# Retiming of the layer-1 GRU epilogue steps on TensorE, ScalarE and VectorE across the two blocks that carry them

A Trainium2 kernel in raw Bass, reviewed for correctness before it was run.

## The reference

~~~python
import numpy as np
import jax
import jax.numpy as jnp
def _softmax(x, axis=-1):
    return jax.nn.softmax(x, axis=axis)
def _gelu(x):
    return jax.nn.gelu(x, approximate=True)
def _silu(x):
    return jax.nn.silu(x)
def _sigmoid(x):
    return jax.nn.sigmoid(x)
def _layernorm(x, axis=-1, eps=1e-05):
    m = jnp.mean(x, axis=axis, keepdims=True)
    v = jnp.var(x, axis=axis, keepdims=True)
    return (x - m) / jnp.sqrt(v + eps)
def _scatter_add(tgt, idx, src, axis=0):
    return tgt.at[idx].add(src)
def _segment_sum(src, seg, n):
    return jax.ops.segment_sum(src, seg, n)
kernel_name = 'mk_adj_resnorm_d2_adj_r2_b7542e'
def setup_inputs(seed: int=0):
    np.random.seed(seed)
    _w = jnp.asarray
    def _rec_inputs():
        import jax
        import jax.numpy as jnp
        _gk = jax.random.key(seed)
        x = -0.000929 + 1 * jax.random.normal(jax.random.fold_in(_gk, 1), (8192, 128), jnp.float32)
        _w = (1.0 + jnp.arange(8192, dtype=jnp.float32)) ** (-0.5)
        _w = _w / _w.mean()
        _pij = jnp.clip(0.000488281 * _w[:, None] * _w[None, :], 0.0, 1.0)
        _a = jax.random.uniform(jax.random.fold_in(_gk, 2), (8192, 8192)) < _pij
        _a = jnp.logical_or(_a, jnp.eye(8192, dtype=bool))
        _af = _a.astype(jnp.float32)
        _af = _af * jax.random.uniform(jax.random.fold_in(_gk, 3), (8192, 8192), jnp.float32, 0.05, 1)
        adj = _af
        return (x, adj)
    x, adj = _rec_inputs()
    def _L0_gnn_setup():
        import jax, jax.numpy as jnp
        import numpy as np
        EPS = 1e-06
        key = jax.random.key(seed)
        k1, k2, k3 = jax.random.split(key, 3)
        N, F_IN, F_OUT = (4096, 128, 128)
        x = jax.random.normal(k1, (N, F_IN), dtype=jnp.float32)
        adj = jax.random.uniform(k2, (N, N), dtype=jnp.float32)
        stdv = 1.0 / np.sqrt(F_OUT)
        weight = jax.random.uniform(k3, (F_IN, F_OUT), dtype=jnp.float32, minval=-stdv, maxval=stdv)
        return {'x': x, 'adj': adj, 'weight': weight}
    _L0_gnn_all = _L0_gnn_setup()
    _L0_gnn_in = {k: v for k, v in _L0_gnn_all.items() if k in ('weight',)}
    del _L0_gnn_all
    def _L1_gnn_setup():
        import jax, jax.numpy as jnp
        import numpy as np
        N, DIM = (8192, 128)
        def _gru_cell(x, h, W_ih, W_hh, b_ih, b_hh):
            gi = x @ W_ih.T + b_ih
            gh = h @ W_hh.T + b_hh
            i_r, i_z, i_n = jnp.split(gi, 3, axis=-1)
            h_r, h_z, h_n = jnp.split(gh, 3, axis=-1)
            r = jax.nn.sigmoid(i_r + h_r)
            z = jax.nn.sigmoid(i_z + h_z)
            n = jnp.tanh(i_n + r * h_n)
            return (1.0 - z) * n + z * h
        key = jax.random.key(seed)
        ks = jax.random.split(key, 8)
        states = jax.random.normal(ks[0], (N, DIM), dtype=jnp.float32)
        adj = jax.random.uniform(ks[1], (N, N), dtype=jnp.float32)
        s = 1.0 / np.sqrt(DIM)
        W_msg = jax.random.uniform(ks[2], (DIM, DIM), minval=-s, maxval=s, dtype=jnp.float32)
        b_msg = jax.random.uniform(ks[3], (DIM,), minval=-s, maxval=s, dtype=jnp.float32)
        W_ih = jax.random.uniform(ks[4], (3 * DIM, DIM), minval=-s, maxval=s, dtype=jnp.float32)
        W_hh = jax.random.uniform(ks[5], (3 * DIM, DIM), minval=-s, maxval=s, dtype=jnp.float32)
        b_ih = jax.random.uniform(ks[6], (3 * DIM,), minval=-s, maxval=s, dtype=jnp.float32)
        b_hh = jax.random.uniform(ks[7], (3 * DIM,), minval=-s, maxval=s, dtype=jnp.float32)
        return {'states': states, 'adj': adj, 'W_msg': W_msg, 'b_msg': b_msg, 'W_ih': W_ih, 'W_hh': W_hh, 'b_ih': b_ih, 'b_hh': b_hh}
    _L1_gnn_all = _L1_gnn_setup()
    _L1_gnn_in = {k: v for k, v in _L1_gnn_all.items() if k in ('W_msg', 'b_msg', 'W_ih', 'W_hh', 'b_ih', 'b_hh')}
    del _L1_gnn_all
    return {'x': x, 'adj': adj, 'L0_gnn_weight': _L0_gnn_in['weight'], 'L1_gnn_W_msg': _L1_gnn_in['W_msg'], 'L1_gnn_b_msg': _L1_gnn_in['b_msg'], 'L1_gnn_W_ih': _L1_gnn_in['W_ih'], 'L1_gnn_W_hh': _L1_gnn_in['W_hh'], 'L1_gnn_b_ih': _L1_gnn_in['b_ih'], 'L1_gnn_b_hh': _L1_gnn_in['b_hh']}
def reference(x, adj, L0_gnn_weight, L1_gnn_W_msg, L1_gnn_b_msg, L1_gnn_W_ih, L1_gnn_W_hh, L1_gnn_b_ih, L1_gnn_b_hh):
    import jax
    import jax.numpy as jnp
    def _L0_gnn_ref(x, adj, weight):
        import jax, jax.numpy as jnp
        import numpy as np
        EPS = 1e-06
        N = adj.shape[0]
        a_tilde = adj + jnp.eye(N, dtype=adj.dtype)
        d_inv_sqrt = jax.lax.rsqrt(jnp.sum(adj, axis=1) + EPS)
        adj_norm = d_inv_sqrt[:, None] * a_tilde * d_inv_sqrt[None, :]
        support = x @ weight
        return adj_norm @ support
    def _L1_gnn_ref(states, adj, W_msg, b_msg, W_ih, W_hh, b_ih, b_hh):
        import jax, jax.numpy as jnp
        import numpy as np
        N, DIM = (8192, 128)
        def _gru_cell(x, h, W_ih, W_hh, b_ih, b_hh):
            gi = x @ W_ih.T + b_ih
            gh = h @ W_hh.T + b_hh
            i_r, i_z, i_n = jnp.split(gi, 3, axis=-1)
            h_r, h_z, h_n = jnp.split(gh, 3, axis=-1)
            r = jax.nn.sigmoid(i_r + h_r)
            z = jax.nn.sigmoid(i_z + h_z)
            n = jnp.tanh(i_n + r * h_n)
            return (1.0 - z) * n + z * h
        agg = adj @ states
        msg = jax.nn.relu(agg @ W_msg.T + b_msg)
        return _gru_cell(msg, states, W_ih, W_hh, b_ih, b_hh)
    x = _layernorm(x + _L0_gnn_ref(x, adj, L0_gnn_weight), axis=-1)
    x = _layernorm(x + _L1_gnn_ref(x, adj, L1_gnn_W_msg, L1_gnn_b_msg, L1_gnn_W_ih, L1_gnn_W_hh, L1_gnn_b_ih, L1_gnn_b_hh), axis=-1)
    return x
_drawn_inputs = setup_inputs
def setup_inputs(seed=0):
    import zlib
    import numpy as np
    out = dict(_drawn_inputs(seed))
    spreads = {}
    factors = {'L1_gnn_b_msg': 8.0, 'L1_gnn_b_ih': 3.22, 'L1_gnn_b_hh': 5.087}
    for name, (base, spread) in spreads.items():
        noise = np.random.default_rng([zlib.crc32(name.encode()), seed]).standard_normal(out[name].shape)
        drawn = base * np.exp(spread * noise) if base else spread * noise
        out[name] = jnp.asarray(drawn.astype(out[name].dtype))
    for name, factor in factors.items():
        out[name] = (out[name] * factor).astype(out[name].dtype)
    return out
~~~

## The kernel before

This version passed the check below.

Parts that the change does not touch are left out, as marked.

~~~python
import concourse.bass as bass
from concourse import mybir
from contextlib import ExitStack
class Tally:
    def __init__(self, eng, name, start=0):
        self.eng = eng
        self.reg = eng.alloc_register(name)
        eng.reg_mov(self.reg, start)
    def now(self):
        return self.eng.snap(self.reg)
    def add(self, n):
        self.eng.reg_add(self.reg, self.reg, n)
class Chain:
    def __init__(self, eng, sem, name):
        self.eng, self.sem, self.tally, self.k, self.base = eng, sem, Tally(eng, name), 0, None
    def begin(self):
        self.k, self.base = 0, self.tally.now()
    def link(self, ins, wait=None):
        ins.then_inc(self.sem, 1)
        self.k += 1
        if wait:
            wait(self.eng, self.sem, self.base + self.k)
# ... lines 23 to 26 left out
def gnn_resnorm_kernel(nc, adj_blocks, x_t, x, w0, wmsg_t, b_msg, wih_t, whh_t, b_ih, b_hh, out):
    f32, f32r = mybir.dt.float32, mybir.dt.float32r
    ALU, ACT = mybir.AluOpType, mybir.ActivationFunctionType
    D = 128
    N = x.shape[0]
    W = 1024
    NP = N // W
    NU = W // 128
    NS = NU // 2
    HALF = 512
    NB = HALF // 128
    RING1 = NP * (NP - 1)
    PROD1 = NP * (NP + 1) // 2
    LN_EPS, DEG_EPS = 1e-5, 1e-6
    BIAS = NU
# ... lines 42 to 44 left out
    with ctx:
        def sb(name, shape, dt=f32, at=ctx):
            return at.enter_context(nc.sbuf_tensor(name, shape, dt))
        def sem(name):
            return ctx.enter_context(nc.semaphore(name))
# ... lines 50 to 75 left out
        NW = len(weights)
# ... lines 77 to 92 left out
        bank = [ctx.enter_context(nc.psum_tensor(f"bank{i}", [128, HALF], f32)) for i in range(8)]
# ... lines 94 to 139 left out
        def part1(steps):
            return {q: s for q, s in steps.items() if q < NU}
        def part2(steps):
            return {q - NU: s for q, s in steps.items() if q >= NU}
        def tail(*epilogues):
            return [step for steps in epilogues for q in sorted(steps) for step in steps[q]]
        block = ctx.enter_context(nc.Block())
        @block.sync
# ... lines 148 to 207 left out
        def _(pe):
# ... lines 209 to 239 left out
                else:
                    if lower:
                        ring_product(0)
                    degrees()
                product1(c + P, diag, diag_in, P * 16 + 16)
                blocks1.add(P + 1)
            pe.wait_ge(consts, 2)
            pe.wait_ge(zeroed, 4)
            pe.wait_ge(weights_in, NW * 16)
            pe.matmul(acc0[0][:, 0:128], zeros[0:1, 0:128], zeros[0:1, 0:128], start=True, stop=True)\
              .then_inc(prod_done, BIAS)
            def support(P, s, first=False):
                pe.wait_ge(xt_in[s], P * 8 + (16 - 8 * s))
                if not first:
                    pe.wait_ge(supp_ready, P - 1)
                for b in range(NU):
                    mm = pe.matmul(supp[s][b // NB][:, (b % NB) * D:(b % NB + 1) * D],
                                   xt[:, s, b * 128:(b + 1) * 128], w0_s[:, :], start=True, stop=True)
                mm.then_inc(supp_done, 1)
            support(0, 0, True)
            support(1, 1, True)
            with pe.Fori(1, NP // 2) as i:
                support(i * 2, 0)
                support(i * 2 + 1, 1)
            panel1(0, 0)
            panel1(1, 1)
            with pe.Fori(2, NP) as P:
                panel1(P, 2)
            units = Tally(pe, "pe_units")
            def multiply(layers, begin, freed=None, steps={}):
                u = units.now()
                for q in range(NU):
                    pe.wait_ge(lo_ready, u + (q + 1))
                    for l in layers:
                        for h in range(2):
                            first = begin and q == 0
                            if first and freed:
                                freed(l, h)
                            cols = slice(h * HALF, (h + 1) * HALF)
                            acc = (acc0, acc1)[l][h][:, :]
                            pe.matmul(acc, f_parts[:, q % 4, 1, l, :], a_hi[:, q % 4, cols],
                                      start=first, stop=False, skip_group_check=True)
                            pe.matmul(acc, f_parts[:, q % 4, 1, l, :], a_lo[:, q % 4, cols],
                                      start=False, stop=False, skip_group_check=True)
                            pe.matmul(acc, f_parts[:, q % 4, 0, l, :], a_hi[:, q % 4, cols],
                                      start=False, stop=True, skip_group_check=True).then_inc(done[l][h], 1)
                    for step in steps.get(q, ()):
                        step()
                units.add(NU)
            def turn(h, p):
                pe.wait_ge(tall_ready[h], p + 1)
                if not isinstance(p, int) or p:
                    pe.wait_ge(turned_used[h], p)
                for b in range(NB):
                    t = pe.transpose(tr[h][:, b * 128:(b + 1) * 128], tall[:, h, b * 128:(b + 1) * 128], ident[:, :])
                t.then_inc(turned[h], 1)
            pe.wait_ge(feat0_ready, 2 * NP)
            turn(0, 0)
            turn(1, 0)
            pe.wait_ge(part_ready, 2 * NP)
            multiply((0, 1), True)
            with pe.Fori(0, NP - 2) as i:
                def freed2(l, h):
                    if l == 0:
                        pe.wait_ge(tall_ready[h], i + 2)
                    else:
                        pe.wait_ge(kept[h], i + 1)
                multiply((0, 1), True, freed2, {0: [lambda: turn(0, i + 1), lambda: turn(1, i + 1)]})
                with pe.Fori(0, i + 1) as k:
                    multiply((0, 1), False)
            def x1_step(h, p):
                pe.wait_ge(x1_ready, p * 2 + (h + 1))
                if h == 1:
                    pe.wait_ge(x1t_ready, p * 2 + 1)
                for b in range(NB):
                    t = pe.transpose(p_tr[:, b * 128:(b + 1) * 128], xin[:, h * NB + b, :], ident[:, :])
                t.then_inc(x1t_done, 1)
            def msg_step(P, h, p):
                wait_alone(pe, agg_ready[h], p + 1)
                pe.matmul(p_msg[:, :], wmsg_s[:, :], part[:, bass.ds(P * W + h * HALF, HALF)], start=True, stop=True)\
                  .then_inc(msg_done, 1)
            def gates_step(h, p):
                pe.wait_ge(msg_ready, p * 2 + (h + 1))
                pe.wait_ge(x1t_ready, p * 2 + (h + 1))
                if h == 1:
                    pe.wait_ge(npre_ready, p * 2 + 1)
                m, s = msgt[:, h, :], x1t[:, h, :]
                for g, bank_g in ((0, p_r), (1, p_z)):
                    pe.matmul(bank_g[:, :], wih_s[:, g * D:(g + 1) * D], m, start=True, stop=False)
                    pe.matmul(bank_g[:, :], whh_s[:, g * D:(g + 1) * D], s, start=False, stop=True)
                pe.matmul(p_in[:, :], wih_s[:, 2 * D:3 * D], m, start=True, stop=True)
                pe.matmul(p_hn[:, :], whh_s[:, 2 * D:3 * D], s, start=True, stop=True).then_inc(gates_done, 1)
            def rows_step(h, p):
                pe.wait_ge(sum_ready, p * 2 + (h + 1))
                pe.wait_ge((x1t_ready, msg_ready)[h], p * 2 + 2)
                for b in range(NB):
                    t = pe.transpose(p_rows[h][:, b * 128:(b + 1) * 128], tall[:, h, b * 128:(b + 1) * 128], ident[:, :])
                t.then_inc(rows_done, 1)
            def gru_steps(P, p):
                return {0: [lambda: x1_step(0, p), lambda: msg_step(P, 0, p)],
                        2: [lambda: gates_step(0, p), lambda: x1_step(1, p), lambda: msg_step(P, 1, p)],
                        4: [lambda: gates_step(1, p)], 6: [lambda: rows_step(0, p)], 9: [lambda: rows_step(1, p)]}
            def freed3(p):
                return lambda l, h: pe.wait_ge(agg_ready[h], p + 1)
            multiply((1,), True, lambda l, h: pe.wait_ge(kept[h], NP - 1),
                     {0: [lambda: turn(0, NP - 1)], 1: [lambda: turn(1, NP - 1)]})
            with pe.Fori(0, NP - 1) as k:
                multiply((1,), False)
            for h in range(2):
                pe.wait_ge(turned_used[h], NP)
            multiply((1,), True, freed3(0), part1(gru_steps(NP - 1, 0)))
            multiply((1,), True, freed3(1), part2(gru_steps(NP - 1, 0)))
            multiply((1,), False, None, part1(gru_steps(0, 1)))
            multiply((1,), False, None, part2(gru_steps(0, 1)))
            with pe.Fori(0, NP - 4) as k:
                multiply((1,), False)
            with pe.Fori(0, NP - 4) as i:
                steps = gru_steps(NP - 2 - i, i + 2)
                multiply((1,), True, freed3(i + 2), part1(steps))
                multiply((1,), False, None, part2(steps))
                with pe.Fori(0, NP - 4 - i) as k:
                    multiply((1,), False)
            multiply((1,), True, freed3(NP - 2), part1(gru_steps(2, NP - 2)))
            multiply((1,), False, None, part2(gru_steps(2, NP - 2)))
            for step in tail(gru_steps(1, NP - 1)):
                step()
        @block.scalar
        def _(act):
            blocks1 = Tally(act, "act_blocks1")
            for dst, src in weights:
                act.dma_start(dst, src).then_inc(weights_in, 16)
            def stage1(c, T):
                for q in range(NU):
                    act.wait_ge(prod_done, c * NU + (q - 4 + 1 + BIAS))
                    act.activation(feat_stage[:, q % 4, :], feat[:, bass.ds(T * NU + q, 1), 0, :]
                                   .rearrange("p o f -> p (o f)"), ACT.Copy).then_inc(staged, 1)
            def panel1(P, lower):
                c = blocks1.now()
                if lower:
                    act.wait_ge(feat0_ready, P * 2)
                    with act.Fori(0, P) as t:
                        stage1(c + t, t)
                act.wait_ge(feat0_ready, P * 2 + 2)
                stage1(c + P, P)
                act.wait_ge(prod_done, (c + P) * NU + (NU + BIAS))
                for h in range(2):
                    act.activation(part[:, bass.ds(P * W + h * HALF, HALF)], acc0[h][:, :], ACT.Copy)\
                       .then_inc(part_ready, 1)
                blocks1.add(P + 1)
            with act.Fori(0, NP // 2) as i:
                for s in range(2):
                    act.wait_ge(supp_done, i * 2 + (s + 1))
                    for h in range(2):
                        ins = act.activation(feat[:, bass.ds(i * (2 * NU) + (s * NU + h * NB), NB), 1, :],
                                             supp[s][h][:, :].rearrange("p (b f) -> p b f", b=NB), ACT.Copy)
                    ins.then_inc(supp_ready, 1)
            panel1(0, False)
            with act.Fori(1, NP) as P:
                panel1(P, True)
            units = Tally(act, "act_units", NU)
            def split_hi(T, sweep, first=False, steps={}):
                u = 0 if first else units.now()
                for q in range(NU):
                    if q % 2 == 0:
                        act.wait_ge(ring_in[q // 2], u * 2 + (RING1 + 1) * 16)
                    if q >= 4 or not first:
                        act.wait_ge(done[1][1], u + (q - 4 + 1))
                    act.activation(a_hi[:, q % 4, :], ring[:, q // 2, q % 2, :], ACT.Copy)
                    to = f_parts[:, q % 4, 1, :, :] if sweep == 2 else f_parts[:, q % 4, :, 1, :]
                    act.activation(to, feat[:, bass.ds(T * NU + q, 1), :, :]
                                   .rearrange("p o l f -> p (o l) f"), ACT.Copy).then_inc(hi_ready, 1)
                    for step in steps.get(q, ()):
                        step(u)
                if not first:
                    units.add(NU)
            def keep(P, h, p):
                def step(u):
                    act.wait_ge(done[1][h], u)
                    act.wait_ge(tall_ready[h], p + 1)
                    act.activation(part[:, bass.ds(P * W + h * HALF, HALF)], acc1[h][:, :], ACT.Copy)\
                       .then_inc(kept[h], 1)
                return step
            act.wait_ge(prod_done, PROD1 * NU + BIAS)
            act.wait_ge(feat1_ready, 2)
            split_hi(NP - 1, 2, first=True)
            with act.Fori(0, NP - 2) as i:
                split_hi(NP - 1, 2, steps={2: [keep(NP - 2 - i, 0, i + 1), keep(NP - 2 - i, 1, i + 1)]})
                act.wait_ge(feat1_ready, i * 2 + 4)
                with act.Fori(0, i + 1) as k:
                    split_hi(NP - 2 - k, 2)
            def x1t_step(h, p):
                def step(u):
                    act.wait_ge(x1t_done, p * 2 + (h + 1))
                    act.activation(x1t[:, h, :], p_tr[:, :], ACT.Copy).then_inc(x1t_ready, 1)
                    act.wait_ge(msg_done, p * 2 + (h + 1))
                    act.activation(msgt[:, h, :], p_msg[:, :], ACT.Relu, bias=bmsg_s[:, 0:1]).then_inc(msg_ready, 1)
                return step
            def rz_step(h, p):
                def step(u):
                    act.wait_ge(gates_done, p * 2 + (h + 1))
                    act.activation(gr[:, h, :], p_r[:, :], ACT.Sigmoid, bias=brz[:, 0:1])
                    act.activation(gz[:, h, :], p_z[:, :], ACT.Sigmoid, bias=brz[:, 1:2], scale=-1.0)\
                       .then_inc(rz_ready, 1)
                return step
            def n_step(h, p):
                def step(u):
                    act.wait_ge(npre_ready, p * 2 + (h + 1))
                    act.activation(gn[:, h, :], gn[:, h, :], ACT.Tanh, bias=bih_s[:, 2:3]).then_inc(n_ready, 1)
                return step
            def gru_steps(p):
                return {3: [x1t_step(0, p)], 5: [rz_step(0, p)], 6: [x1t_step(1, p)], 7: [n_step(0, p)],
                        8: [rz_step(1, p)], 10: [n_step(1, p)]}
            def round_step(T):
                def step(u):
                    act.activation(rounded.bitcast(f32r), feat[:, bass.ds(T * NU, NU), 1, :], ACT.Copy)\
                       .then_inc(x1_rounded, 1)
                return step
            def keep_hi_step(T, n):
                def step(u):
                    wait_alone(act, x1_lo_kept, n + 1)
                    act.activation(feat[:, bass.ds(T * NU, NU), 1, :], rounded, ACT.Copy).then_inc(x1_hi_kept, 1)
                return step
            round_step(NP - 1)(None)
            keep_hi_step(NP - 1, 0)(None)
            act.wait_ge(x1_hi_kept, 1)
            split_hi(NP - 1, 3, steps={2: [keep(0, 0, NP - 1), keep(0, 1, NP - 1)], 3: [round_step(NP - 2)],
                                       6: [keep_hi_step(NP - 2, 1)]})
            act.wait_ge(feat1_ready, 2 * NP)
            with act.Fori(0, NP - 2) as k:
                wait_alone(act, x1_hi_kept, k + 2)
                split_hi(NP - 2 - k, 3, steps={3: [round_step(NP - 3 - k)], 6: [keep_hi_step(NP - 3 - k, k + 2)]})
            act.wait_ge(x1_hi_kept, NP)
            split_hi(0, 3)
            split_hi(0, 3, steps=part1(gru_steps(0)))
            split_hi(NP - 2, 3, steps=part2(gru_steps(0)))
            split_hi(NP - 3, 3, steps=part1(gru_steps(1)))
            split_hi(NP - 4, 3, steps=part2(gru_steps(1)))
            with act.Fori(0, NP - 4) as k:
                split_hi(NP - 5 - k, 3)
            with act.Fori(0, NP - 4) as i:
                split_hi(NP - 3 - i, 3, steps=part1(gru_steps(i + 2)))
                split_hi(NP - 4 - i, 3, steps=part2(gru_steps(i + 2)))
                with act.Fori(i, NP - 4) as k:
                    split_hi(NP - 5 - k, 3)
            split_hi(1, 3, steps=part1(gru_steps(NP - 2)))
            split_hi(0, 3, steps=part2(gru_steps(NP - 2)))
            for step in tail(gru_steps(NP - 1)):
                step(None)
        @block.vector
        def _(dve):
            chain = Chain(dve, dve_chain, "dve_chain_at")
            dve.memset(zeros[:, :], 0.0)
            dve.memset(ones[:, :], 1.0).then_inc(zeroed, 2)
            dve.memset(eps_ln[:, :, :], LN_EPS).then_inc(zeroed, 1)
            dve.wait_ge(weights_in, NW * 16)
            dve.tensor_tensor(brz[:, 0:1], bih_s[:, 0:1], bhh_s[:, 0:1], ALU.add)
            dve.scalar_tensor_tensor(brz[:, 1:2], bih_s[:, 1:2], -1.0, bhh_s[:, 1:2], ALU.mult, ALU.subtract)\
               .then_inc(zeroed, 1)
            cs = colsum[:, :, :].rearrange("p u c -> p (u c)")
            def add_up(tile, sem_done, first=False):
                t = tile.rearrange("p u c -> p (u c)")
                if first:
                    dve.tensor_copy(cs, t).then_inc(sem_done, 1)
                else:
                    dve.tensor_tensor(cs, cs, t, ALU.add).then_inc(sem_done, 1)
            dve.memset(mhalf[:, :, :], -0.5).then_inc(sum_done, NS)
            def ring_sum(n, s, first=False):
                dve.wait_ge(ring_in[s], n * 16 + 16)
                if not first:
                    dve.wait_ge(sum_done, n * NS + (NS + s))
                add_up(ring[:, s], sum_done, first=first)
            def sums(n, blocks, diag_sums=None):
                with dve.Fori(0, blocks) as k:
                    if diag_sums is not None:
                        dve.wait_ge(dsum_done, diag_sums)
                    for s in range(NS):
                        ring_sum(n + k, s)
            def diag_sums(P, value):
                for s in range(NS):
                    dve.wait_ge(diag_in[s], P * 16 + 16)
                    if s == 0:
                        dve.wait_ge(sum_done, value)
                    else:
                        dve.wait_ge(dsum_done, P * NS + s)
                    add_up(diag[:, s], dsum_done)
            def start_sums(P):
                for s in range(2, NS):
                    ring_sum(P * (NP - 1), s)
            def end_sums(P, last=False):
                dve.wait_ge(sum_done, P * ((NP - 1) * NS) + NP * NS)
                dve.wait_ge(dsum_done, P * NS + NS)
                dve.tensor_tensor(csum[:, :], colsum[:, 0, :], colsum[:, 1, :], ALU.add).then_inc(csum_ready, 1)
                if not last:
                    dve.wait_ge(csum_ready, P + 1)
                    ring_sum(P * (NP - 1) + (NP - 1), 0, first=True)
                dve.wait_ge(deg_done, P + 1)
                dve.tensor_scalar(deg[:, :, 0], p_deg[:, 0:NU], DEG_EPS, None, ALU.add).then_inc(deg_ready, 1)
                if not last:
                    ring_sum(P * (NP - 1) + (NP - 1), 1)
                wait_alone(dve, dinv_ready, P + 1)
                for h in range(2):
                    t0 = P * NU + h * NB
                    dve.tensor_tensor(feat[:, bass.ds(t0, NB), 0, :], feat[:, bass.ds(t0, NB), 1, :],
                                      dinv[:, bass.ds(t0, NB), :].to_broadcast([128, NB, D]), ALU.mult)\
                       .then_inc(feat0_ready, 1)
            ring_sum(0, 0, first=True)
            ring_sum(0, 1)
            with dve.Fori(0, 2) as P:
                start_sums(P)
                sums(P * (NP - 1) + 1, NP - 2)
                diag_sums(P, P * ((NP - 1) * NS) + NP * NS)
                end_sums(P)
# ... lines 552 to 580 left out
                for b in range(NB):
                    last = dve.bn_stats(stats[:, h, b, :], rows(b))
                chain.link(last, wait_alone)
                for b in range(NB):
                    last = dve.bn_aggr(mv[:, h, b, :], stats[:, h, b, :])
                last.then_inc(var_ready, 1)
            def normalize(h, rows, to, at):
                dve.wait_ge(rstd_ready, at)
                for b in range(NB):
                    last = dve.tensor_scalar(to(b), rows(b), mv[:, h, b, 0:1], rstd[:, h, b, :],
                                             ALU.subtract, ALU.mult)
                return last
            def tall_step(P, h, p):
                def step(u):
                    wait_alone(dve, done[0][h], u)
                    dve.tensor_tensor(tall[:, h, :], part[:, bass.ds(P * W + h * HALF, HALF)], acc0[h][:, :],
                                      ALU.add).then_inc(tall_ready[h], 1)
                return step
            def rows_step(P, h, p):
                def step(u):
                    t0 = P * NU + h * NB
                    yh = y[:, h, :, :]
                    dve.wait_ge(turned[h], p + 1)
                    ins = dve.tensor_tensor(yh, feat[:, bass.ds(t0, NB), 0, :],
                                            tr[h][:, :].rearrange("p (b f) -> p b f", b=NB), ALU.add)
                    chain.link(ins)
                    ins = dve.tensor_tensor(yh, yh, dinv[:, bass.ds(t0, NB), :].to_broadcast([128, NB, D]), ALU.mult)
                    ins.then_inc(turned_used[h], 1)
                    dve.wait_ge(turned_used[h], p + 1)
                    dve.wait_ge(xin_in, p * 16 + 16)
                    chain.link(dve.tensor_tensor(yh, yh, xin[:, h * NB:(h + 1) * NB, :], ALU.add))
                    norm_stats(h, lambda b: y[:, h, b, :])
                return step
            def x1_step(P, h, p):
                def step(u):
                    t0 = P * NU + h * NB
                    normalize(h, lambda b: y[:, h, b, :],
                              lambda b: feat[:, bass.ds(t0 + b, 1), 1, :].rearrange("p o f -> p (o f)"),
                              p * 2 + (h + 1)).then_inc(feat1_ready, 1)
                return step
            def layer0_steps(P, p):
                return {2: [tall_step(P, 0, p), tall_step(P, 1, p)], 4: [rows_step(P, 0, p)],
                        5: [rows_step(P, 1, p), x1_step(P, 0, p)], 6: [x1_step(P, 1, p)]}
            dve.wait_ge(feat0_ready, 2 * NP)
            chain.begin()
            for h in range(2):
                dve.wait_ge(part_ready, 2 * NP)
                cols = slice((NP - 1) * W + h * HALF, (NP - 1) * W + (h + 1) * HALF)
                ins = dve.tensor_copy(tall[:, h, :], part[:, cols])
                ins.then_inc(tall_ready[h], 1)
                dve.wait_ge(tall_ready[h], 1)
                chain.link(dve.memset(part[:, cols], 0.0))
            for h in range(2):
                rows_step(NP - 1, h, 0)(0)
                x1_step(NP - 1, h, 0)(0)
            chain.end()
            dve.wait_ge(feat1_ready, 2)
            split_lo(NP - 1, 2, first=True)
            with dve.Fori(0, NP - 2) as i:
                split_lo(NP - 1, 2, steps=layer0_steps(NP - 2 - i, i + 1))
                wait_alone(dve, feat1_ready, i * 2 + 4)
                with dve.Fori(0, i + 1) as k:
                    split_lo(NP - 2 - k, 2)
            def agg_step(P, h):
                def step(u):
                    wait_alone(dve, done[1][h], u)
                    half = part[:, bass.ds(P * W + h * HALF, HALF)]
                    dve.tensor_tensor(half, half, acc1[h][:, :], ALU.add).then_inc(agg_ready[h], 1)
                return step
            def npre_step(h, p):
                def step(u):
                    n = gn[:, h, :]
                    dve.wait_ge(rz_ready, p * 2 + (h + 1))
                    chain.link(dve.scalar_tensor_tensor(n, p_hn[:, :], bhh_s[:, 2:3], gr[:, h, :], ALU.add, ALU.mult))
                    dve.tensor_tensor(n, n, p_in[:, :], ALU.add).then_inc(npre_ready, 1)
                return step
            def sum_step(h, p):
                def step(u):
                    t = tall[:, h, :]
                    dve.wait_ge(x1t_ready, p * 2 + (h + 1))
                    dve.wait_ge(n_ready, p * 2 + (h + 1))
                    chain.link(dve.tensor_tensor(t, x1t[:, h, :], gn[:, h, :], ALU.subtract))
                    chain.link(dve.tensor_tensor(t, t, gz[:, h, :], ALU.mult))
                    dve.scalar_tensor_tensor(t, x1t[:, h, :], 2.0, t, ALU.mult, ALU.subtract).then_inc(sum_ready, 1)
                return step
            def new_row(h, b):
                return p_rows[h][:, b * 128:(b + 1) * 128]
            def out_stats_step(h, p):
                def step(u):
                    dve.wait_ge(rows_done, p * 2 + (h + 1))
                    norm_stats(h, lambda b: new_row(h, b))
                return step
            def out_step(h, p):
                def step(u):
                    normalize(h, lambda b: new_row(h, b), lambda b: y[:, h, b, :], p * 2 + (2 * NP + h + 1))\
                        .then_inc(rows_used, 1)
                return step
            def agg_steps(P):
                return {1: [agg_step(P, 0), agg_step(P, 1)]}
            def gru_steps(p):
                return {5: [npre_step(0, p)], 7: [sum_step(0, p)],
                        8: [npre_step(1, p)], 10: [sum_step(1, p), out_stats_step(0, p)], 11: [out_step(0, p)],
                        12: [out_stats_step(1, p)], 13: [out_step(1, p)]}
            def keep_lo_step(T, n):
                def step(u):
                    wait_alone(dve, x1_rounded, n + 1)
                    dve.tensor_tensor(feat[:, bass.ds(T * NU, NU), 0, :], feat[:, bass.ds(T * NU, NU), 1, :],
                                      rounded, ALU.subtract).then_inc(x1_lo_kept, 1)
                return step
            keep_lo_step(NP - 1, 0)(None)
            steps = layer0_steps(0, NP - 1)
            steps[4] = [keep_lo_step(NP - 2, 1)] + steps[4]
            split_lo(NP - 1, 3, steps=steps)
            dve.wait_ge(feat1_ready, 2 * NP)
            with dve.Fori(0, NP - 2) as k:
                split_lo(NP - 2 - k, 3, steps={4: [keep_lo_step(NP - 3 - k, k + 2)]})
            split_lo(0, 3)
            split_lo(0, 3, steps=agg_steps(NP - 1) | part1(gru_steps(0)))
            split_lo(NP - 2, 3, steps=agg_steps(0) | part2(gru_steps(0)))
            split_lo(NP - 3, 3, steps=part1(gru_steps(1)))
            split_lo(NP - 4, 3, steps=part2(gru_steps(1)))
            with dve.Fori(0, NP - 4) as k:
                split_lo(NP - 5 - k, 3)
            with dve.Fori(0, NP - 4) as i:
                split_lo(NP - 3 - i, 3, steps=agg_steps(NP - 2 - i) | part1(gru_steps(i + 2)))
                split_lo(NP - 4 - i, 3, steps=part2(gru_steps(i + 2)))
                with dve.Fori(i, NP - 4) as k:
                    split_lo(NP - 5 - k, 3)
            split_lo(1, 3, steps=agg_steps(2) | part1(gru_steps(NP - 2)))
            split_lo(0, 3, steps=part2(gru_steps(NP - 2)))
            u = units.now()
            chain.begin()
            for step in tail(agg_steps(1), gru_steps(NP - 1)):
                step(u)
            chain.end()
        @block.gpsimd
        def _(pool):
            pool.memset(ident[:, :], 0.0).then_inc(consts, 0 + 1)
            pool.wait_ge(consts, 1)
            pool.affine_select(out=ident[:, :], in_=ident[:, :], compare_op=ALU.not_equal, fill=1.0,
                               base=0, pattern=[[-1, 128]], channel_multiplier=1).then_inc(consts, 1)
            pool.wait_ge(zeroed, 4)
            pool.wait_ge(sum_done, NS)
            def load_xt(P, s):
                pool.dma_start(xt[:, s, :], x_t[:, bass.ds(P * W, W)]).then_inc(xt_in[s], 16)
            load_xt(0, 0)
            load_xt(1, 1)
            with pool.Fori(1, NP // 2) as i:
                for s in range(2):
                    wait_alone(pool, supp_done, i * 2 + (s - 1))
                    load_xt(i * 2 + s, s)
            with pool.Fori(0, NP) as P:
                pool.wait_ge(deg_ready, P + 1)
                pool.tensor_tensor(dinv[:, bass.ds(P * NU, NU), :], deg[:, :, :], mhalf[:, :, :], ALU.pow)\
                    .then_inc(dinv_ready, 1)
            def deviation(h, at):
                pool.wait_ge(var_ready, at)
                pool.tensor_tensor(var[:, h, :, :], mv[:, h, :, 1:2], eps_ln[:, 0:NB, :], ALU.add).then_inc(veps_ready, 1)
                pool.wait_ge(veps_ready, at)
                pool.tensor_tensor(rstd[:, h, :, :], var[:, h, :, :], mhalf[:, 0:NB, :], ALU.pow).then_inc(rstd_ready, 1)
            with pool.Fori(0, NP) as p:
                pool.dma_start(xin[:, :, :], x_rows[:, bass.ds((NP - 1 - p) * NU, NU), :]).then_inc(xin_in, 16)
                for h in range(2):
                    deviation(h, p * 2 + (h + 1))
            pool.wait_ge(x1_hi_kept, NP)
            def layer1(P, p):
                for h in range(2):
                    t0 = P * NU + h * NB
                    pool.tensor_tensor(xin[:, h * NB:(h + 1) * NB, :], feat[:, bass.ds(t0, NB), 0, :],
                                       feat[:, bass.ds(t0, NB), 1, :], ALU.add).then_inc(x1_ready, 1)
                for h in range(2):
                    deviation(h, p * 2 + (2 * NP + h + 1))
                    pool.wait_ge(rows_used, p * 2 + (h + 1))
                    pool.dma_start(out_rows[:, bass.ds(P * NU + h * NB, NB), :], y[:, h, :, :])\
                        .then_inc(stored[h], 16)
                for h in range(2):
                    wait_alone(pool, stored[h], p * 16 + 16)
            layer1(NP - 1, 0)
            layer1(0, 1)
            with pool.Fori(0, NP - 2) as i:
                layer1(NP - 2 - i, i + 2)
def kernel(x, adj, L0_gnn_weight, L1_gnn_W_msg, L1_gnn_b_msg, L1_gnn_W_ih, L1_gnn_W_hh, L1_gnn_b_ih, L1_gnn_b_hh):
    import numpy as np
    import concourse.bacc as bacc
    from concourse.bass_utils import run_bass_kernel_spmd
    W, NP, D = 1024, 8, 128
    a = np.asarray(adj).reshape(NP, W, NP, 4, 2, 128).transpose(0, 2, 3, 5, 4, 1)
    blocks = np.empty((NP * NP, 4, 128, 2, W), a.dtype)
    for P in range(NP):
        for k in range(NP):
            blocks[P * NP + k] = a[P, (P - k) % NP]
    c = np.ascontiguousarray
    arrays = {
        "adj_blocks": blocks,
        "x_t": c(np.asarray(x).T),
        "x": c(np.asarray(x)),
        "w0": c(np.asarray(L0_gnn_weight)),
        "wmsg_t": c(np.asarray(L1_gnn_W_msg).T),
        "b_msg": c(np.asarray(L1_gnn_b_msg).reshape(1, D).T),
        "wih_t": c(np.asarray(L1_gnn_W_ih).T),
        "whh_t": c(np.asarray(L1_gnn_W_hh).T),
        "b_ih": c(np.asarray(L1_gnn_b_ih).reshape(3, D).T),
        "b_hh": c(np.asarray(L1_gnn_b_hh).reshape(3, D).T),
    }
    nc = bacc.Bacc("TRN2", target_bir_lowering=False, num_devices=1)
    aps = {n: nc.dram_tensor(n, v.shape, mybir.dt.from_np(v.dtype), kind="ExternalInput").ap()
           for n, v in arrays.items()}
    out = nc.dram_tensor("out", (NP * W, D), mybir.dt.float32, kind="ExternalOutput").ap()
    gnn_resnorm_kernel(nc, **aps, out=out)
    return run_bass_kernel_spmd(nc, [arrays], core_ids=[0]).results[0]["out"]
~~~

## The change

The GRU epilogue of each finished panel is spread over sixteen units of the next panels' multiplication, as step tables keyed by unit number. The change issues the gate matmuls one unit sooner on the tensor engine and pulls the sigmoid, tanh, pre-activation and blend steps forward on the scalar and vector engines. The output statistics and normalisation are spread more evenly over the second block. The aim is a shorter dependency chain and fewer stalls in the steady-state split and multiply pipeline.

~~~diff
--- before.py
+++ after.py
@@ -336,10 +336,10 @@
                     t = pe.transpose(p_rows[h][:, b * 128:(b + 1) * 128], tall[:, h, b * 128:(b + 1) * 128], ident[:, :])
                 t.then_inc(rows_done, 1)
             def gru_steps(P, p):
                 return {0: [lambda: x1_step(0, p), lambda: msg_step(P, 0, p)],
-                        2: [lambda: gates_step(0, p), lambda: x1_step(1, p), lambda: msg_step(P, 1, p)],
-                        4: [lambda: gates_step(1, p)], 6: [lambda: rows_step(0, p)], 9: [lambda: rows_step(1, p)]}
+                        1: [lambda: gates_step(0, p), lambda: x1_step(1, p), lambda: msg_step(P, 1, p)],
+                        3: [lambda: gates_step(1, p)], 6: [lambda: rows_step(0, p)], 9: [lambda: rows_step(1, p)]}
             def freed3(p):
                 return lambda l, h: pe.wait_ge(agg_ready[h], p + 1)
             multiply((1,), True, lambda l, h: pe.wait_ge(kept[h], NP - 1),
                      {0: [lambda: turn(0, NP - 1)], 1: [lambda: turn(1, NP - 1)]})
@@ -446,10 +446,10 @@
                     act.wait_ge(npre_ready, p * 2 + (h + 1))
                     act.activation(gn[:, h, :], gn[:, h, :], ACT.Tanh, bias=bih_s[:, 2:3]).then_inc(n_ready, 1)
                 return step
             def gru_steps(p):
-                return {3: [x1t_step(0, p)], 5: [rz_step(0, p)], 6: [x1t_step(1, p)], 7: [n_step(0, p)],
-                        8: [rz_step(1, p)], 10: [n_step(1, p)]}
+                return {3: [x1t_step(0, p)], 4: [rz_step(0, p)], 5: [x1t_step(1, p)], 6: [n_step(0, p)],
+                        7: [rz_step(1, p)], 8: [n_step(1, p)]}
             def round_step(T):
                 def step(u):
                     act.activation(rounded.bitcast(f32r), feat[:, bass.ds(T * NU, NU), 1, :], ACT.Copy)\
                        .then_inc(x1_rounded, 1)
@@ -677,11 +677,11 @@
                 return step
             def agg_steps(P):
                 return {1: [agg_step(P, 0), agg_step(P, 1)]}
             def gru_steps(p):
-                return {5: [npre_step(0, p)], 7: [sum_step(0, p)],
-                        8: [npre_step(1, p)], 10: [sum_step(1, p), out_stats_step(0, p)], 11: [out_step(0, p)],
-                        12: [out_stats_step(1, p)], 13: [out_step(1, p)]}
+                return {5: [npre_step(0, p)], 6: [sum_step(0, p)],
+                        7: [npre_step(1, p)], 9: [sum_step(1, p)], 10: [out_stats_step(0, p)], 11: [out_step(0, p)],
+                        13: [out_stats_step(1, p)], 14: [out_step(1, p)]}
             def keep_lo_step(T, n):
                 def step(u):
                     wait_alone(dve, x1_rounded, n + 1)
                     dve.tensor_tensor(feat[:, bass.ds(T * NU, NU), 0, :], feat[:, bass.ds(T * NU, NU), 1, :],
~~~

## The check

The check is the build for the chip, then a run in the instruction-level simulator with its race detector on. The run must end, and the outputs must be finite and agree with the reference within bounds. The ways it can end:

A. it passes
B. a data race: two accesses to the same memory (SBUF, PSUM or DRAM) that nothing orders, a PSUM bank conflict among them
C. a semaphore race: a wait that different increments can meet, or an increment or clear that is not ordered with a wait and can change what the wait sees
D. deadlock or hang: instructions wait on each other for ever, whether the build finds the cycle, the simulator stops, or the run times out
E. NaN or inf turns up in an output or on the way
F. wrong values: finite, but they differ from the reference by more than the check allows
G. a read of memory that was never written or still holds another tile's data, or an access out of bounds
H. the build refuses the kernel: no space, an operand or instruction that the hardware rules do not allow, or a check of the builder such as low-precision accumulation
I. the chip stops the program with an error

## The review, before the run

**Model.** Write M(q) for TensorE's unit q, H(q) for ScalarE's high split and L(q) for VectorE's low split. M(q) needs L(q), L(q) needs H(q), and H(q) needs M(q-4) through `act.wait_ge(done[1][1], u + (q - 4 + 1))`. Steps at q run after the engine's own unit q. Part of `split_lo` is not shown; it is taken to run `steps.get(q)` as its twin does.

**Cross-engine waits at the new positions**
- TensorE step 1, `gates_step(0)`, needs ScalarE step 3. H(3) needs only M(-1), and `x1t_step(0)` needs only TensorE step 0. Safe.
- TensorE step 3, `gates_step(1)`, needs ScalarE step 5 and VectorE step 5. H(5) needs M(1), already issued. `rz_step(0)` at 4 needs gates from TensorE step 1. Safe.
- ScalarE 6 needs `npre_step(0)` at VectorE 5; VectorE 6 needs ScalarE 6; VectorE 7 needs ScalarE 7, which needs TensorE 3. Safe.
- ScalarE 8 needs VectorE 7; VectorE 9 needs ScalarE 8; TensorE 9 needs VectorE 9. Safe.

**PSUM reuse**
- `p_tr` half 1 waits for `x1t_ready`, and `p_msg` half 1 follows the `msg_ready` wait of `gates_step(0)` in program order. Safe.
- The gate banks, half 1, are guarded by `npre_ready`, together with `x1t_ready`, which follows `rz_step(0)` on ScalarE. For the next panel, `msg_ready` follows `n_step(1)`, which waited for `npre_ready`. Safe.
- The next panel's `x1_step(0)` waits for `x1_ready`, which GpSimd raises only after both `rows_used` waits and both stores. This also protects `y`, `x1t` and `tall`.

**Chain counts.** `npre_step(1)` moves from part 2 to part 1, so its link moves too. `begin` takes the base from a register, so only the sum matters.

**Step tables.** The calls merge dictionaries: `steps=agg_steps(NP - 1) | part1(gru_steps(0))`, and one call merges with part 2: `split_lo(NP - 2, 3, steps=agg_steps(0) | part2(gru_steps(0)))`.
- `agg_steps(P)` is `{1: [agg_step(P, 0), agg_step(P, 1)]}`.
- Part 1 now has VectorE keys 5, 6 and 7, so there is no clash.
- Part 2 subtracts `NU` = 8. The old keys 8, 10, 11, 12, 13 became 0, 2, 3, 4, 5. The new keys 9, 10, 11, 13, 14 become 1, 2, 3, 5, 6.
- Key 1 now appears on both sides. Python's `|` keeps the right-hand list, so `[sum_step(1, 0)]` replaces both `agg_step(0, h)` entries. They are never emitted.

This merge deserves the least trust, so the counts follow.
- `agg_steps(NP - 1)` in the preceding block raises `agg_ready[h]` to 1.
- The matching TensorE block is `multiply((1,), True, freed3(1), part2(gru_steps(NP - 1, 0)))`. At q = 0, `freed3(1)` waits for `agg_ready[h]` ≥ 2.
- The only producer that could give 2 at this point was the lost `agg_step(0, h)`. The next one is in the later loop `agg_steps(NP - 2 - i)`.
- TensorE therefore stops before M(0). ScalarE issues H(0) to H(3), then waits at q = 4 for `done[1][1]` ≥ u + 1, which M(0) would give.
- VectorE can run `sum_step(1, 0)`, `out_stats_step(0, 0)` and `out_step(0, 0)`, then needs H(4) for L(4). GpSimd waits for `var_ready` from `out_stats_step(1, 0)` at unit 13.
- No engine can reach the next `agg_step`, so the cycle is closed.

Had it not stopped, panel 0's aggregate would be missing, but no output of that panel gets that far. Nothing before this point loses an ordering, so no race should be reported first. Shapes, dtypes, operands and allocations are unchanged, so a build refusal is unlikely.

In the tail, `tail(agg_steps(1), gru_steps(NP - 1))` concatenates instead of merging and is unaffected.

Chances: A 2%, B 2%, C 1%, D 92%, E 0.5%, F 1%, G 0.5%, H 0.5%, I 0.5%.

Forecast: D

## The result

The version deadlocked.

~~~text
DeadlockException: Deadlock detected!
simulate(): machine quiescent with 22 timeline(s) still parked — deadlock:
  core 0 I-1974: parked on DeviceAcquire { device: Engine { engine: PE, component: WAIT_STAGE }, role: OTHER, parts: DeviceParts { mask: 65535, mode: 0 } }
  core 0 I-1974: parked on SemWait { wait: SyncWait { sync_type: semaphore, id: 150, ant_name: Some("agg_ready0"), wait_mode: sem_ge_imm, wait_value: Some(2), wait_reg: None }, receive_overhead_ns: 29 }
  core 0 I-1975: parked on DeviceAcquire { device: Engine { engine: PE, component: WAIT_STAGE }, role: OTHER, parts: DeviceParts { mask: 65535, mode: 0 } }
  core 0 I-1976: parked on DeviceAcquire { device: Engine { engine: PE, component: WAIT_STAGE }, role: OTHER, parts: DeviceParts { mask: 65535, mode: 0 } }
  core 0 I-1978: parked on DeviceAcquire { device: Engine { engine: PE, component: WAIT_STAGE }, role: OTHER, parts: DeviceParts { mask: 65535, mode: 0 } }
  core 0 I-1979: parked on DeviceAcquire { device: Engine { engine: PE, component: WAIT_STAGE }, role: OTHER, parts: DeviceParts { mask: 65535, mode: 0 } }
  core 0 I-1980: parked on DeviceAcquire { device: Engine { engine: PE, component: WAIT_STAGE }, role: OTHER, parts: DeviceParts { mask: 65535, mode: 0 } }
  core 0 I-1982: parked on DeviceAcquire { device: Engine { engine: PE, component: WAIT_STAGE }, role: OTHER, parts: DeviceParts { mask: 65535, mode: 0 } }
  core 0 I-3842: parked on SemWait { wait: SyncWait { sync_type: semaphore, id: 133, ant_name: Some("done11"), wait_mode: sem_ge_reg, wait_value: None, wait_reg: Some("Activation_tmp_3839") }, receive_overhead_ns: 8 }
  core 0 I-3843: parked on DeviceAcquire { device: Engine { engine: Activation, component: WAIT_STAGE }, role: OTHER, parts: DeviceParts { mask: 65535, mode: 0 } }
  core 0 I-3845: parked on DeviceAcquire { device: Engine { engine: Activation, component: WAIT_STAGE }, role: OTHER, parts: DeviceParts { mask: 65535, mode: 0 } }
  core 0 I-5875: parked on SemWait { wait: SyncWait { sync_type: semaphore, id: 128, ant_name: Some("hi_ready"), wait_mode: sem_ge_reg, wait_value: None, wait_reg: Some("DVE_tmp_5872") }, receive_overhead_ns: 7 }
  core 0 I-5877: parked on DeviceAcquire { device: Engine { engine: DVE, component: WAIT_STAGE }, role: OTHER, parts: DeviceParts { mask: 65535, mode: 0 } }
  core 0 I-6661: parked on SemWait { wait: SyncWait { sync_type: semaphore, id: 143, ant_name: Some("var_ready"), wait_mode: sem_ge_imm, wait_value: Some(18), wait_reg: None }, receive_overhead_ns: 35 }
[cut]
~~~

## The repair

A later version passed the same check. Against the failing version:

~~~diff
--- before.py
+++ after.py
@@ -673,19 +673,19 @@
             def out_step(h, p):
                 def step(u):
                     normalize(h, lambda b: new_row(h, b), lambda b: y[:, h, b, :], p * 2 + (2 * NP + h + 1))\
                         .then_inc(rows_used, 1)
                 return step
             def agg_steps(P):
                 return {1: [agg_step(P, 0), agg_step(P, 1)]}
             def gru_steps(p):
                 return {5: [npre_step(0, p)], 6: [sum_step(0, p)],
-                        7: [npre_step(1, p)], 9: [sum_step(1, p)], 10: [out_stats_step(0, p)], 11: [out_step(0, p)],
+                        7: [npre_step(1, p)], 8: [sum_step(1, p)], 10: [out_stats_step(0, p)], 11: [out_step(0, p)],
                         13: [out_stats_step(1, p)], 14: [out_step(1, p)]}
             def keep_lo_step(T, n):
                 def step(u):
                     wait_alone(dve, x1_rounded, n + 1)
                     dve.tensor_tensor(feat[:, bass.ds(T * NU, NU), 0, :], feat[:, bass.ds(T * NU, NU), 1, :],
                                       rounded, ALU.subtract).then_inc(x1_lo_kept, 1)
                 return step
             keep_lo_step(NP - 1, 0)(None)
             steps = layer0_steps(0, NP - 1)
~~~

## Why

**The fault.** The VectorE table now holds `9: [sum_step(1, p)]`. One call merges the second half of that table with the aggregate steps: `split_lo(NP - 2, 3, steps=agg_steps(0) | part2(gru_steps(0)))`. `part2` renumbers by `q - NU`, and `NU` is 8, so key 9 becomes key 1. `agg_steps` uses key 1 as well: `{1: [agg_step(P, 0), agg_step(P, 1)]}`.

Python's `|` keeps the right-hand value for a shared key. Both `agg_step(0, h)` calls vanish from the program, and only `sum_step(1, 0)` is emitted at unit 1. Before the change, key 10 for `sum_step(1, p)` became 2 and nothing clashed.

**Code order.** On VectorE, the block with `agg_steps(NP - 1)` comes first and raises each `agg_ready[h]` to 1. The next block should raise it to 2 and does not. The next `agg_step` is in the later `Fori` loop.

On TensorE, `multiply((1,), True, freed3(0), ...)` comes first and needs 1. Next is `multiply((1,), True, freed3(1), part2(gru_steps(NP - 1, 0)))`, whose `pe.wait_ge(agg_ready[h], p + 1)` needs 2 before its unit 0. Its first such wait is for h = 0. That fits the printed wait on `agg_ready0` with value 2.

**How the rest stop.**
- TensorE never issues unit 0. ScalarE can split units 0 to 3 and at unit 4 waits for `done[1][1]` at u + 1. The tool shows it on `done11`.
- VectorE then lacks the high half of unit 4. The tool shows it on `hi_ready`.
- GpSimd waits for `var_ready` 18, which is `p * 2 + (2 * NP + h + 1)` with p = 0 and h = 1. Its producer is `out_stats_step(1, 0)` at key 13, unit 5 of this block.

The GpSimd line pins the loss. In `layer1` that wait follows `pool.wait_ge(rows_used, p * 2 + (h + 1))` for h = 0, so `out_step(0, 0)` has run. That step sits at key 11, unit 3 of the same block, so VectorE is past unit 1 and yet `agg_ready0` is short of 2. The aggregate step was not late; it was absent. VectorE must reach the loop to raise the count, and it cannot pass unit 4 without TensorE. The cycle is closed.

**The repair.** One key changes: `9: [sum_step(1, p)]` becomes `8: [sum_step(1, p)]`. After `part2` it is key 0, so the merged table keeps key 0 and key 1. Both `agg_step(0, h)` calls are emitted again and `agg_ready[h]` can reach 2. This cures the deadlock: the missing increment comes back and no wait is weakened.

Moving the sum to unit 8 is compatible with ScalarE's `8: [n_step(1, p)]`, which raises the `n_ready` it needs; the passing run confirms this. In the merges with `part1`, the GRU half holds keys 5, 6 and 7, none of which is key 1, so they do not clash.

Every other line of the retiming stays in the repaired version and passes: the TensorE keys 1 and 3, all ScalarE keys, the other VectorE keys and the later output steps. They have nothing to do with the fault. The `|` merge itself stays, so another step placed at key 9 of the VectorE table would lose the aggregate again.

**Not settled.** The tool output is cut, and the `done11` and `hi_ready` waits compare with registers whose values are not printed. That ScalarE and VectorE stand at unit 4 comes from counting and from the GpSimd wait.

## On a chip

The fault would do harm on a chip: the instructions that raise `agg_ready[h]` to 2 at that point are absent from the built program, so the engines would wait on each other for ever. This rests on the code and on the Trainium skill's page "Debugging Trainium Hangs", which names an unsatisfiable set of semaphore waits as a cause of kernel hangs; a chip run is not run.

## The review in hindsight

The review named the right letter and the right cause. The deciding step was to renumber the new VectorE keys as `part2` does ("The new keys 9, 10, 11, 13, 14 become 1, 2, 3, 5, 6") and lay them beside the key of `agg_steps`, with Python's rule that `|` keeps the right-hand list.

It then counted `agg_ready[h]`: 1 from the preceding block, 2 demanded by `freed3(1)`. It followed the stop through ScalarE at `done[1][1]`, VectorE without the high half of unit 4, and GpSimd on `var_ready`. The tool printed waits on the same semaphores, with value 2 for `agg_ready0` and 18 for `var_ready`.

The places it closed as safe, the cross-engine step order and the PSUM reuse, are kept by the repair and pass, except that the sum it checked at VectorE 9 now runs at VectorE 8. No real flaw bears on the forecast. One loose spot is the sentence on what would follow "Had it not stopped", which argues about a case that the count had already ruled out.

## What to carry to other kernels

When steps are kept in tables keyed by position and the tables are merged with `|`, compute the keys after every renumbering and look for a shared key at each merge: a clash drops a step without any message. After moving a key, count the increments that the emitted program still makes for each semaphore, and compare them with the next wait in code order. A retiming that is sound in every dependency can still fail because an unrelated step was overwritten.
